# A change to a kernel

A Trainium2 kernel in Tile. Each change is traced through the code before it is run; then its result is given, and at the end why.

## The inputs

From the reference program:

~~~python
kernel_name = 'mk_gps_d1_gnn_r8_cf39e1'
~~~

The reference program's inputs, by name, type and shape:

~~~text
x: float32 [12500, 256]
src: int32 [200000]
dst: int32 [200000]
edge_weight: float32 [200000]
L0_gnn_W: float32 [256, 256]
L0_gnn_b: float32 [256]
L0_mix_Wqkv: float32 [1536, 256]
L0_mix_Wout: float32 [256, 512]
L0_mix_bout: float32 [256]
L0_ffn_gate_w: float32 [256, 8]
L0_ffn_gate_b: float32 [8]
L0_ffn_w1: float32 [8, 256, 1024]
L0_ffn_b1: float32 [8, 1024]
L0_ffn_w2: float32 [8, 1024, 256]
L0_ffn_b2: float32 [8, 256]
~~~

## The kernel

This version passes the check below. Parts that the changes do not touch are left out, as marked.

~~~python
from contextlib import ExitStack
import concourse.bass as bass
import concourse.tile as tile
from concourse import mybir
from concourse.bass import ds
from concourse._compat import with_exitstack
F32 = mybir.dt.float32
BF = mybir.dt.bfloat16
I32 = mybir.dt.int32
AF = mybir.ActivationFunctionType
OP = mybir.AluOpType
AX = mybir.AxisListType
PSUM = bass.MemoryType.PSUM
DRAM = bass.MemoryType.DRAM
Off = bass.IndirectOffsetOnAxis
N, D, NE = 12500, 256, 200000
# ... lines 17 to 23 stand in the diff
NS = NB + NB % 2
EB = 125
EC = NE // EB
# ... lines 27 to 37 stand in the diff
FMAX = 3.4028234663852886e38
MAGIC = 12582912.0
@with_exitstack
def gps_layer(ctx: ExitStack, tc: tile.TileContext, x, src, dst, ew, gW, gb, Wqkv, Wout, bout,
              gate_w, gate_b, w1, b1, w2, b2, out):
    nc = tc.nc
    V, S, G, T, SY = nc.vector, nc.scalar, nc.gpsimd, nc.tensor, nc.sync
    ctx.enter_context(tc.manual_schedule())
    cst = ctx.enter_context(tc.tile_pool(name="cst", bufs=1))
    dram = ctx.enter_context(tc.tile_pool(name="dram", bufs=1, space=DRAM))
# ... lines 48 to 54 stand in the diff
    dif = cst.tile([128, 128], I32, name="dif")
    G.iota(dif, pattern=[[1, 128]], base=0, channel_multiplier=-1)
    ident = cst.tile([128, 128], F32, name="ident")
    V.tensor_scalar(ident, dif, 0.0, None, op0=OP.is_equal)
    identb = cst.tile([128, 128], BF, name="identb")
    V.tensor_copy(identb, ident)
    lows = cst.tile([128, 128], BF, name="lows")
    V.tensor_scalar(lows, dif, 0.0, None, op0=OP.is_gt)
    lowi = cst.tile([128, 128], BF, name="lowi")
    V.tensor_scalar(lowi, dif, 0.0, None, op0=OP.is_ge)
    onesb = cst.tile([128, 128], BF, name="onesb")
    V.memset(onesb, 1.0)
    iof = cst.tile([128, 128], F32, name="iof")
    G.iota(iof, pattern=[[1, 128]], base=0, channel_multiplier=0, allow_small_or_imprecise_dtypes=True)
    iob = cst.tile([128, 128], BF, name="iob")
    V.tensor_copy(iob, iof)
    ut_i = cst.tile([128, CT, CT + 1], I32, name="ut_i")
    G.iota(ut_i, pattern=[[-1, CT], [1, CT + 1]], base=0, channel_multiplier=0)
    U = cst.tile([128, CT, CT + 1], BF, name="U")
    V.tensor_scalar(U, ut_i, 0.0, None, op0=OP.is_gt)
    bias = cst.tile([128, D], F32, name="bias")
    bias2 = cst.tile([128, D], F32, name="bias2")
    SY.dma_start(bias, bcast(gb, 128, D))
    SY.dma_start(bias2, bcast(bout, 128, D))
    V.tensor_add(bias, bias, bias2)
    epsc = cst.tile([128, 1], F32, name="epsc")
    V.memset(epsc, EPS)
    Mw = cst.tile([128, 2, D], F32, name="Mw")
    zr = cst.tile([128, 4096], F32, name="zr")
    G.memset(zr, 0.0)
    def zero_lists():
        flat = L_d.rearrange("a b -> (a b)")
        tot = LRR * 2
        per = tot // 128
        v = flat.rearrange("(p q) -> p q", p=128)
        for q in range(0, per, 4096):
            SY.dma_start(v[:, q:min(per, q + 4096)], zr[:, :min(per, q + 4096) - q])
    wp = ctx.enter_context(tc.tile_pool(name="wp", bufs=1))
    WgT = wp.tile([128, 2, D], F32, name="WgT")
    WkvT = wp.tile([128, 2, 2 * H * DH], F32, name="WkvT")
    WoT = wp.tile([128, 4, D], F32, name="WoT")
    Wq = wp.tile([128, 4, D], F32, name="Wq")
    with tc.tile_pool(name="pw", bufs=2) as pw, tc.tile_pool(name="pwp", bufs=2, space=PSUM) as pwp:
        wg = pw.tile([128, 2, D], F32, name="wg")
        SY.dma_start(wg, gW.rearrange("(a p) c -> p a c", p=128))
        SY.dma_start(Wq, Wqkv[0:512].rearrange("(a p) c -> p a c", p=128))
        wo = pw.tile([128, 2, 512], F32, name="wo")
        SY.dma_start(wo, Wout.rearrange("(a p) c -> p a c", p=128))
        cent = pw.tile([128, 128], F32, name="cent")
        V.tensor_copy(cent, ident)
        for h in range(2):
            hs = slice(h * 64, h * 64 + 64)
            V.tensor_scalar(cent[hs, hs], cent[hs, hs], -1.0 / DH, None, op0=OP.add)
        wkv = pw.tile([128, 8, D], F32, name="wkv")
        SY.dma_start(wkv, Wqkv[512:1536].rearrange("(a p) c -> p a c", p=128))
        for a in range(2):
            p = pwp.tile([128, 2, 128], F32, name="p")
            for c in range(2):
                T.transpose(p[:, c, :], wg[:, a, c * 128:(c + 1) * 128], ident)
            S.activation(WgT[:, :, a * 128:(a + 1) * 128], p, AF.Copy)
        for a in range(4):
            p = pwp.tile([128, 2, 128], F32, name="p")
            for c in range(2):
                T.transpose(p[:, c, :], wo[:, c, a * 128:(a + 1) * 128], ident)
            S.activation(WoT[:, a, :], p.rearrange("p a b -> p (a b)"), AF.Copy)
        for a in range(8):
            p = pwp.tile([128, 2, 128], F32, name="p")
            for c in range(2):
                T.matmul(p[:, c, :], wkv[:, a, c * 128:(c + 1) * 128], cent, start=True, stop=True)
            S.activation(WkvT[:, :, a * 128:(a + 1) * 128], p, AF.Copy)
    ecst = ctx.enter_context(ExitStack())
    ep = ecst.enter_context(tc.tile_pool(name="ep", bufs=1))
    key = ep.tile([EB, EC], F32, name="key")
    sbh = ep.tile([EB, EC], BF, name="sbh")
    wv = ep.tile([EB, EC], F32, name="wv")
    SY.dma_start(wv, ew.rearrange("(p c) -> p c", p=EB))
    with tc.tile_pool(name="ep0", bufs=1) as ep0:
        si = ep0.tile([EB, EC], I32, name="si")
        di = ep0.tile([EB, EC], I32, name="di")
        SY.dma_start(si, src.rearrange("(p c) -> p c", p=EB))
        SY.dma_start(di, dst.rearrange("(p c) -> p c", p=EB))
        sf = ep0.tile([EB, EC], F32, name="sf")
        sb = ep0.tile([EB, EC], F32, name="sb")
        V.tensor_copy(sf, si)
        V.tensor_scalar(sb, sf, 1.0 / B, -(B - 1) / (2 * B), op0=OP.mult, op1=OP.add)
        V.tensor_scalar(sb, sb, MAGIC, None, op0=OP.add)
        V.tensor_scalar(sb, sb, MAGIC, None, op0=OP.subtract)
        V.tensor_copy(sbh, sb)
        V.scalar_tensor_tensor(sf, sb, -float(B), sf, op0=OP.mult, op1=OP.add)
# ... lines 144 to 158 stand in the diff
        def sort_one(c):
            cs = slice(c * CT, (c + 1) * CT)
            O[c] = so.tile([EB, CT, NS], BF, name="O", bufs=4)
            V.tensor_tensor(O[c], iob[:EB, None, :NS].to_broadcast([EB, CT, NS]),
                            sbh[:, cs, None].to_broadcast([EB, CT, NS]), op=OP.is_equal)
        def sort_hot(c):
            pf = sps.tile([NS, CT + 1], F32, name="pf", bufs=2)
            for t in range(CT):
                T.matmul(pf, O[c][:, t, :], U[:EB, t, :], start=(t == 0), stop=(t == CT - 1))
            Of[c] = so.tile([EB, CT, NS], F32, name="Of", bufs=5)
            S.activation(Of[c], O[c], AF.Copy)
# ... lines 170 to 176 stand in the diff
            V.tensor_tensor(cnt[:, 1:2], cnt[:, 1:2], pf[:, CT:CT + 1], op=OP.max)
        def sort_count(c):
            cb[c] = so.tile([EB, CT, NS], BF, name="cb")
            for g in range(4):
                pc = sps.tile([EB, 4, NS], F32, name="pc", bufs=2)
                T.matmul(pc, lows[:EB, :EB], O[c][:, 4 * g:4 * g + 4, :], start=True, stop=False)
                for t in range(4):
                    T.matmul(pc[:, t, :], cc[c][:, 4 * g + t:4 * g + t + 1].to_broadcast([NS, EB]),
                             identb[:NS, :NS], start=False, stop=(t == 3))
                S.activation(cb[c][:, 4 * g:4 * g + 4, :], pc, AF.Copy)
        def sort_rank(c):
            cs = slice(c * CT, (c + 1) * CT)
            V.tensor_tensor(cb[c], cb[c], O.pop(c), op=OP.mult)
            f5 = so.tile([EB, CT, NS // 2], BF, name="f5")
            V.tensor_tensor(f5, cb[c][:, :, :NS // 2], cb[c][:, :, NS // 2:], op=OP.add)
            rk = so.tile([EB, CT], BF, name="rk")
            with nc.allow_low_precision("one term of the sum is not zero"):
                V.tensor_reduce(rk, f5, axis=AX.X, op=OP.add)
            R = so.tile([EB, CT, RC], BF, name="R")
            V.tensor_tensor(R, iob[:EB, None, :RC].to_broadcast([EB, CT, RC]),
                            rk[:, :, None].to_broadcast([EB, CT, RC]), op=OP.is_equal)
            Rm[c] = so.tile([EB, CT, RC, 2], F32, name="Rm", bufs=3)
            G.tensor_tensor(Rm[c][:, :, :, 0], R, key[:, cs, None].to_broadcast([EB, CT, RC]), op=OP.mult)
            G.tensor_tensor(Rm[c][:, :, :, 1], R, wv[:, cs, None].to_broadcast([EB, CT, RC]), op=OP.mult)
        def sort_place(c):
            pm = sps.tile([NS, RC, 2], F32, name="pm")
            for t in range(CT):
                T.matmul(pm, Of[c][:, t, :], Rm[c][:, t], start=(t == 0), stop=(t == CT - 1))
            ms = so.tile([NS, RC, 2], F32, name="ms", bufs=3)
# ... lines 206 to 212 stand in the diff
            for i in range(NCH + 5):
                if 0 <= i - 5 < NCH:
                    sort_store(i - 5, ms.pop(i - 5))
                if i < NCH:
                    sort_one(i)
                if 0 <= i - 1 < NCH:
                    sort_sum(i - 1, pf.pop(i - 1))
                    sort_count(i - 1)
                yield
                if 0 <= i - 4 < NCH:
                    ms[i - 4] = sort_place(i - 4)
                if i < NCH:
                    pf[i] = sort_hot(i)
# ... lines 226 to 278 stand in the diff
        V.tensor_scalar(ov[:, 1:2], cnt[:, 1:2], float(RC), None, op0=OP.is_gt)
        po = sps.tile([2, NS], F32, name="pf", bufs=2)
        T.matmul(po, ov, ident[:NS, :NS], start=True, stop=True)
        o1 = so.tile([2, 1], F32, name="o1")
        V.tensor_reduce(o1, po, axis=AX.X, op=OP.max)
        po2 = sps.tile([1, 2], F32, name="pm")
        T.matmul(po2, o1, ident[:2, :2], start=True, stop=True)
        o2 = so.tile([1, 1], F32, name="o2")
        V.tensor_reduce(o2, po2, axis=AX.X, op=OP.max)
        bad = cst.tile([1, 1], I32, name="bad")
        V.tensor_copy(bad, o2)
    ecst.close()
    badv = nc.values_load(bad[0:1, 0:1], min_val=0, max_val=1)
    with tc.If(badv > 0):
        with tc.tile_pool(name="fb", bufs=1) as fb, tc.tile_pool(name="fbp", bufs=1, space=PSUM) as fbp:
            zero_lists()
            with tc.For_i(0, EC) as i:
                s_i = fb.tile([EB, 1], I32, name="s_i")
                d_i = fb.tile([EB, 1], I32, name="d_i")
                w_i = fb.tile([EB, 1], F32, name="w_i")
                for t, a in ((s_i, src), (d_i, dst), (w_i, ew)):
                    SY.dma_start(t, a.rearrange("(c p) -> c p", p=EB)[ds(i, 1), :].rearrange("c p -> p c"))
                m = fb.tile([EB, D], F32, name="m")
                G.indirect_dma_start(out=m, out_offset=None, in_=z_d[:, :], in_offset=Off(ap=d_i[:, :1], axis=0))
                V.tensor_scalar(m, m, w_i, None, op0=OP.mult)
                s_f = fb.tile([EB, 1], F32, name="s_f")
                V.tensor_copy(s_f, s_i)
                pe = fbp.tile([EB, EB], F32, name="pe")
                T.matmul(pe, s_f.to_broadcast([EB, EB]), ident[:EB, :EB], start=True, stop=True)
                eq = fb.tile([EB, EB], F32, name="eq")
                V.tensor_scalar(eq, pe, s_f, None, op0=OP.is_equal)
                pq = fbp.tile([EB, D], F32, name="pq")
                T.matmul(pq, eq, m, start=True, stop=True)
                low = fb.tile([EB, EB], F32, name="low")
                V.tensor_scalar(low, dif[:EB, :EB], 0.0, None, op0=OP.is_lt)
                V.tensor_tensor(low, low, eq, op=OP.mult)
                du = fb.tile([EB, 1], F32, name="du")
                V.tensor_reduce(du, low, axis=AX.X, op=OP.add)
                V.tensor_scalar(du, du, BIG, None, op0=OP.mult)
                w_x = fb.tile([EB, 1], I32, name="w_x")
                V.tensor_tensor(w_x, du, s_f, op=OP.add)
                cur = fb.tile([EB, D], F32, name="cur")
                G.indirect_dma_start(out=cur, out_offset=None, in_=xr_d[:, :], in_offset=Off(ap=s_i[:, :1], axis=0))
                V.tensor_add(cur, cur, pq)
                G.indirect_dma_start(out=xr_d[:, :], out_offset=Off(ap=w_x[:, :1], axis=0), in_=cur, in_offset=None,
                                     bounds_check=N - 1, oob_is_err=False)
    rcst = ctx.enter_context(ExitStack())
    gp = rcst.enter_context(tc.tile_pool(name="gp", bufs=2))
    ap_ = rcst.enter_context(tc.tile_pool(name="ap_", bufs=2))
    rp = rcst.enter_context(tc.tile_pool(name="rp", bufs=2))
    ps = rcst.enter_context(tc.tile_pool(name="ps", bufs=1, space=PSUM))
    gwt = rp.tile([128, 2, E], F32, name="gwt", bufs=1)
    SY.dma_start(gwt, gate_w.rearrange("(a p) e -> p a e", p=128))
    gbt = rp.tile([128, E], F32, name="gbt", bufs=1)
    SY.dma_start(gbt, bcast(gate_b, 128, E))
    rev = rp.tile([128, E], F32, name="rev", bufs=1)
    V.tensor_scalar(rev, iof[:, :E], -1.0, float(E), op0=OP.mult, op1=OP.add)
    lim = rp.tile([128, E], F32, name="lim", bufs=1)
    V.tensor_scalar(lim, iof[:, :E], float(CAP), float(CAP), op0=OP.mult, op1=OP.add)
    base = rp.tile([128, E], F32, name="base", bufs=1)
    V.tensor_scalar(base, iof[:, :E], float(CAP), -1.0, op0=OP.mult, op1=OP.add)
    tok = rp.tile([128, 1], F32, name="tok", bufs=1)
    G.iota(tok, pattern=[[1, 1]], base=1, channel_multiplier=1, allow_small_or_imprecise_dtypes=True)
# ... lines 342 to 530 stand in the diff
        b1r = xw.tile([E * F // 128, 128], F32, name="b1r", bufs=1)
        SY.dma_start(b1r, b1.rearrange("e (f p) -> (e f) p", p=128))
        pb = xps.tile([128, 512], F32, name="pb", bufs=1)
        T.transpose(pb[:, :64], b1r, ident[:64, :64])
        b1t = xw.tile([128, E, F // 128], F32, name="b1t", bufs=1)
        S.activation(b1t.rearrange("p a b -> p (a b)"), pb[:, :64], AF.Copy)
        b2t = xw.tile([128, E * D], F32, name="b2t", bufs=1)
        SY.dma_start(b2t, bcast(b2, 128, E * D))
        for e in range(E):
            w1t = xw.tile([128, 2, F], F32, name="w1t")
            SY.dma_start(w1t, w1[e].rearrange("(a p) f -> p a f", p=128))
            w2t = xw.tile([128, 8, D], F32, name="w2t")
            SY.dma_start(w2t, w2[e].rearrange("(a p) d -> p a d", p=128))
            for s0 in range(0, CAP, 512):
                ns = min(512, CAP - s0)
                nt = (ns + 127) // 128
                rt = xp.tile([128, 4, RW], F32, name="rt")
                full = ns // 128
                r0 = e * CAP + s0
                if full:
                    SY.dma_start(rt[:, :full], rb_d[r0:r0 + full * 128].rearrange("(a p) c -> p a c", p=128))
                if ns % 128:
                    SY.dma_start(rt[:ns % 128, full], rb_d[r0 + full * 128:r0 + ns])
                xt = xp.tile([128, 2, 512], F32, name="ext")
                for i in range(nt):
                    n = min(128, ns - i * 128)
                    pt = xps.tile([128, 2, 128], F32, name="ept")
                    for c in range(2):
                        T.transpose(pt[:, c, :n], rt[:n, i, c * 128:(c + 1) * 128], ident[:n, :n])
                    S.activation(xt[:, :, i * 128:i * 128 + n], pt[:, :, :n], AF.Copy)
                hT = xp.tile([128, 8, 512], F32, name="hT")
                for f in range(8):
                    ph = xps.tile([128, 512], F32, name="ph")
                    for c in range(2):
                        T.matmul(ph[:, :ns], w1t[:, c, f * 128:(f + 1) * 128], xt[:, c, :ns],
                                 start=(c == 0), stop=(c == 1))
                    S.activation(hT[:, f, :ns], ph[:, :ns], AF.Relu, bias=b1t[:, e, f:f + 1])
                for i in range(nt):
                    n = min(128, ns - i * 128)
                    py = xps.tile([128, D], F32, name="epy")
                    for f in range(8):
                        T.matmul(py[:n], hT[:, f, i * 128:i * 128 + n], w2t[:, f, :], start=(f == 0), stop=(f == 7))
                    y = xp.tile([128, D], F32, name="y")
                    V.tensor_tensor(y[:n], py[:n], b2t[:n, e * D:(e + 1) * D], op=OP.add)
                    V.tensor_scalar(y[:n], y[:n], rt[:n, i, 2 * D:2 * D + 1], None, op0=OP.mult)
                    u = xp.tile([128, D], F32, name="u")
                    V.tensor_scalar(u[:n], y[:n], FMAX, 1.0e4, op0=OP.is_gt, op1=OP.mult)
                    v2 = xp.tile([128, D], F32, name="v2")
                    V.tensor_scalar(v2[:n], y[:n], -FMAX, -1.0e4, op0=OP.is_lt, op1=OP.mult)
                    V.tensor_tensor(u[:n], u[:n], v2[:n], op=OP.add)
                    fin = xp.tile([128, D], I32, name="fin")
                    V.tensor_scalar(fin[:n], y[:n], 0.0, 0.0, op0=OP.mult, op1=OP.is_equal)
                    V.copy_predicated(u[:n], fin[:n], y[:n])
                    V.tensor_tensor(u[:n], u[:n], rt[:n, i, D:2 * D], op=OP.add)
                    ti = xp.tile([128, 1], F32, name="ti")
                    V.tensor_scalar(ti[:n], rt[:n, i, 2 * D + 1:2 * D + 2], 0.0, BIG, op0=OP.is_equal, op1=OP.mult)
                    tj = xp.tile([128, 1], I32, name="tj")
                    V.scalar_tensor_tensor(tj[:n], rt[:n, i, 2 * D + 1:2 * D + 2], -1.0, ti[:n], op0=OP.add,
                                           op1=OP.add)
                    G.indirect_dma_start(out=out, out_offset=Off(ap=tj[:n, :1], axis=0), in_=u[:n], in_offset=None,
                                         bounds_check=N - 1, oob_is_err=False)
_INS = ["x", "src", "dst", "edge_weight", "L0_gnn_W", "L0_gnn_b", "L0_mix_Wqkv", "L0_mix_Wout", "L0_mix_bout",
        "L0_ffn_gate_w", "L0_ffn_gate_b", "L0_ffn_w1", "L0_ffn_b1", "L0_ffn_w2", "L0_ffn_b2"]
def kernel(**inputs):
# ... lines 595 to 599 left out
    for name in _INS:
        a = np.ascontiguousarray(inputs[name])
        arrays[f"in_{name}_dram"] = a
        args.append(nc.dram_tensor(f"in_{name}_dram", a.shape, mybir.dt.from_np(a.dtype), kind="ExternalInput").ap())
    args.append(nc.dram_tensor("out_0_dram", (N, D), F32, kind="ExternalOutput").ap())
# ... lines 605 to 608 left out
~~~

## The check

Each version is built for the chip and then run in the instruction-level simulator with its race detector on. The run must end, and the outputs must be finite and agree with the reference within bounds. A version can fail by a data race, a semaphore race, a deadlock, NaN or inf, wrong values, a read of memory that it has not written, or a refusal by the build. The simulator fills memory that was never written with NaN and refuses most reads of bytes that still belong to an earlier tile. Tile gives a tile its slot at its first write; tiles of one tag take their slots in the order in which the code first writes them, while other ready work may be reordered; a deadlock over slots is found when the kernel is built.

## Change 1, to the kernel above

~~~diff
--- before.py
+++ after.py
@@ -17,7 +17,7 @@
 H, DH = 8, 64
 E, F, CAP = 8, 1024, 1954
 EPS = 1e-5
-B = 122
+B = 116
 NB = -(-N // B)
 NL = N - (NB - 1) * B
 NP = NB * B
@@ -27,11 +27,11 @@
 CT = 16
 NCH = EC // CT
 RC = 48
-TB = 17
+TB = 16
 LCAP = TB * 128
 LROW = LCAP + RC
-LRR = -(-NS * LROW // 64) * 64
-GB = 10
+LRR = -(-NS * LROW // (64 * RC)) * 64 * RC
+GB = 12
 RW = 2 * D + 2
 RBR = -(-E * CAP // 128) * 128
 BIG = 1.0e6
@@ -48,7 +48,7 @@
     z_d = dram.tile([NP, D], F32, name="z_d")
     xr_d = dram.tile([NP, D], F32, name="xr_d")
     xt_d = dram.tile([NB, 128, 2 * B], F32, name="xt_d")
-    L_d = dram.tile([LRR, 2], F32, name="L_d")
+    L_d = dram.tile([LRR // RC, 2 * RC], F32, name="L_d")
     rb_d = dram.tile([RBR, RW], F32, name="rb_d")
     def bcast(ap, p, n, off=0):
         return bass.AP(tensor=ap.tensor, offset=ap.offset + off, ap=[[0, p], [1, n]])
@@ -144,15 +144,17 @@
         V.tensor_copy(key, di)
         V.scalar_tensor_tensor(key, key, 128.0, sf, op0=OP.mult, op1=OP.add)
     zero_lists()
-    rbz = rb_d.rearrange("a b -> (a b)").rearrange("(p q) -> p q", p=128)
-    perz = RBR * RW // 128
-    for q in range(0, perz, 4096):
-        n = min(perz, q + 4096) - q
-        SY.dma_start(rbz[:, q:q + n], zr[:, :n])
+    def zero_rows():
+        v = rb_d.rearrange("a b -> (a b)").rearrange("(p q) -> p q", p=128)
+        per = RBR * RW // 128
+        for q in range(0, per, 4096):
+            n = min(per, q + 4096) - q
+            SY.dma_start(v[:, q:q + n], zr[:, :n])
+            yield
     cnt = cst.tile([NS, 2], F32, name="cnt")
     V.memset(cnt, 0.0)
     lbase = cst.tile([NS, 1], F32, name="lbase")
-    G.iota(lbase, pattern=[[1, 1]], base=0, channel_multiplier=LROW, allow_small_or_imprecise_dtypes=True)
+    G.iota(lbase, pattern=[[1, 1]], base=0, channel_multiplier=2 * LROW, allow_small_or_imprecise_dtypes=True)
     with tc.tile_pool(name="so", bufs=2) as so, tc.tile_pool(name="zp", bufs=2) as zp, \
             tc.tile_pool(name="sps", bufs=1, space=PSUM) as sps:
         O, Of, cc, oi, cb, Rm = {}, {}, {}, {}, {}, {}
@@ -170,7 +172,9 @@
             cc[c] = so.tile([NS, CT], BF, name="cc")
             S.activation(cc[c], pf[:, :CT], AF.Copy)
             oi[c] = so.tile([NS, 1], I32, name="oi", bufs=6)
-            V.scalar_tensor_tensor(oi[c], cnt[:, 0:1], float(LCAP), lbase, op0=OP.min, op1=OP.add)
+            of = so.tile([NS, 1], F32, name="of")
+            V.tensor_scalar(of, cnt[:, 0:1], float(LCAP), 2.0, op0=OP.min, op1=OP.mult)
+            V.tensor_add(oi[c], of, lbase)
             return pf
         def sort_sum(c, pf):
             V.tensor_add(cnt[:, 0:1], cnt[:, 0:1], pf[:, CT:CT + 1])
@@ -206,7 +210,7 @@
             S.activation(ms, pm, AF.Copy)
             return ms
         def sort_store(c, ms):
-            G.indirect_dma_start(out=L_d[:, :], out_offset=Off(ap=oi.pop(c)[:, :1], axis=0),
+            G.indirect_dma_start(out=L_d[:, :], out_offset=Off(ap=oi.pop(c)[:, :1], axis=1),
                                  in_=ms.rearrange("p a b -> p (a b)"), in_offset=None)
         def sort_gen():
             pf, ms = {}, {}
@@ -226,53 +230,78 @@
                 if 0 <= i - 2 < NCH:
                     sort_rank(i - 2)
                 yield
+        def z_load(g, xg):
+            nb = min(4, NB - g)
+            xg[g] = zp.tile([B, 4, D], F32, name="xg", bufs=3)
+            if g + nb < NB:
+                SY.dma_start(xg[g][:, :nb], x[g * B:(g + nb) * B].rearrange("(b p) d -> p b d", p=B))
+                return
+            V.memset(xg[g][:, nb - 1], 0.0)
+            if nb > 1:
+                SY.dma_start(xg[g][:, :nb - 1], x[g * B:(NB - 1) * B].rearrange("(b p) d -> p b d", p=B))
+            SY.dma_start(xg[g][:NL, nb - 1], x[(NB - 1) * B:])
         def z_gen():
-            for g in range(0, NB, 4):
+            xg, mv, rs, xn, zs, pt = {}, {}, {}, {}, {}, {}
+            z_load(0, xg)
+            z_load(4, xg)
+            def stats(g):
                 nb = min(4, NB - g)
-                rows = slice(g * B, (g + nb) * B)
-                xg = zp.tile([B, 4, D], F32, name="xg")
-                if g + nb < NB:
-                    SY.dma_start(xg[:, :nb], x[rows].rearrange("(b p) d -> p b d", p=B))
-                else:
-                    V.memset(xg[:, nb - 1], 0.0)
-                    SY.dma_start(xg[:, :nb - 1], x[g * B:(NB - 1) * B].rearrange("(b p) d -> p b d", p=B))
-                    SY.dma_start(xg[:NL, nb - 1], x[(NB - 1) * B:])
+                if g + 8 < NB:
+                    z_load(g + 8, xg)
                 st = zp.tile([B, 4, 6], F32, name="st")
-                mv = zp.tile([B, 4, 2], F32, name="mv")
+                mv[g] = zp.tile([B, 4, 2], F32, name="mv")
                 for b in range(nb):
-                    V.bn_stats(st[:, b], xg[:, b])
+                    V.bn_stats(st[:, b], xg[g][:, b])
                 for b in range(nb):
-                    V.bn_aggr(mv[:, b], st[:, b])
-                rs = zp.tile([B, 4], F32, name="rs")
-                S.activation(rs[:, :nb], mv[:, :nb, 1], AF.Sqrt, bias=epsc[:B])
-                V.reciprocal(rs[:, :nb], rs[:, :nb])
-                xn = zp.tile([B, 4, D], F32, name="xn")
+                    V.bn_aggr(mv[g][:, b], st[:, b])
+                rs[g] = zp.tile([B, 4], F32, name="rs")
+                S.activation(rs[g][:, :nb], mv[g][:, :nb, 1], AF.Sqrt, bias=epsc[:B])
+            def norm(g):
+                nb = min(4, NB - g)
+                V.reciprocal(rs[g][:, :nb], rs[g][:, :nb])
+                xn[g] = zp.tile([B, 4, D], F32, name="xn")
                 for b in range(nb):
-                    V.tensor_scalar(xn[:, b], xg[:, b], mv[:, b, 0:1], rs[:, b:b + 1],
+                    V.tensor_scalar(xn[g][:, b], xg[g][:, b], mv[g][:, b, 0:1], rs[g][:, b:b + 1],
                                     op0=OP.subtract, op1=OP.mult)
                 xr = zp.tile([B, 4, D], F32, name="xr")
-                G.tensor_tensor(xr[:, :nb], xg[:, :nb], bias[:B, None, :].to_broadcast([B, nb, D]), op=OP.add)
-                SY.dma_start(xr_d[rows].rearrange("(b p) d -> p b d", p=B), xr[:, :nb])
+                G.tensor_tensor(xr[:, :nb], xg.pop(g)[:, :nb], bias[:B, None, :].to_broadcast([B, nb, D]), op=OP.add)
+                SY.dma_start(xr_d[g * B:(g + nb) * B].rearrange("(b p) d -> p b d", p=B), xr[:, :nb])
+                zs[g] = zp.tile([B, 4, D], F32, name="zs")
+            def turn(b):
+                p = sps.tile([128, 2, B], F32, name="pt", bufs=1)
+                for c in range(2):
+                    T.transpose(p[:, c, :], xn[b // 4 * 4][:, b % 4, c * 128:(c + 1) * 128], ident[:B, :B])
+                pt[b] = zp.tile([128, 2, B], F32, name="xt", bufs=3)
+                S.activation(pt[b], p, AF.Copy)
+                SY.dma_start(xt_d[b], pt[b].rearrange("p a b -> p (a b)"))
+            def mul(b):
+                g = b // 4 * 4
+                pz = sps.tile([B, D], F32, name="pz", bufs=1)
+                for c in range(2):
+                    T.matmul(pz, pt[b][:, c, :], WgT[:, c, :], start=(c == 0), stop=(c == 1))
+                S.activation(zs[g][:, b % 4], pz, AF.Copy)
+                if b == NB - 1 or b % 4 == 3:
+                    nb = min(4, NB - g)
+                    SY.dma_start(z_d[g * B:(g + nb) * B].rearrange("(b p) d -> p b d", p=B), zs[g][:, :nb])
+            for i in range(NB + 7):
+                if i % 4 == 0 and i < NB:
+                    stats(i)
+                if i % 4 == 2 and 0 <= i - 2 < NB:
+                    norm(i - 2)
+                if 0 <= i - 6 < NB:
+                    mul(i - 6)
+                if 0 <= i - 5 < NB:
+                    turn(i - 5)
                 yield
-                zs = zp.tile([B, 4, D], F32, name="zs")
-                for b in range(nb):
-                    pt = sps.tile([128, 2, B], F32, name="pt", bufs=1)
-                    for c in range(2):
-                        T.transpose(pt[:, c, :], xn[:, b, c * 128:(c + 1) * 128], ident[:B, :B])
-                    xt = zp.tile([128, 2, B], F32, name="xt", bufs=3)
-                    S.activation(xt, pt, AF.Copy)
-                    SY.dma_start(xt_d[g + b], xt.rearrange("p a b -> p (a b)"))
-                    pz = sps.tile([B, D], F32, name="pz", bufs=2)
-                    for c in range(2):
-                        T.matmul(pz, xt[:, c, :], WgT[:, c, :], start=(c == 0), stop=(c == 1))
-                    S.activation(zs[:, b], pz, AF.Copy)
-                    if b % 2:
-                        yield
-                SY.dma_start(z_d[rows].rearrange("(b p) d -> p b d", p=B), zs[:, :nb])
-        zg = z_gen()
-        for _ in sort_gen():
-            next(zg, None)
+        zg, zrg = z_gen(), zero_rows()
+        for i, _ in enumerate(sort_gen()):
+            if i >= 4:
+                next(zg, None)
+            if i > 40 and i % 4 == 0:
+                next(zrg, None)
         for _ in zg:
+            pass
+        for _ in zrg:
             pass
         ov = so.tile([NS, 2], F32, name="ov")
         V.tensor_scalar(ov[:, 0:1], cnt[:, 0:1], float(LCAP), None, op0=OP.is_gt)
@@ -342,189 +371,295 @@
     there = rp.tile([128, 1], F32, name="there", bufs=1)
     V.tensor_scalar(there, tok, float(NL), None, op0=OP.is_le)
     eb = {}
-    NEB = 56
-    def gather_gen():
-        for q in range(-(-NB // GB)):
-            ng = min(GB, NB - q * GB)
-            mt = gp.tile([128, GB, TB, 2], F32, name="mt")
-            lv = bass.AP(tensor=L_d.tensor, offset=L_d[q * GB * LROW:, :].offset,
-                         ap=[[2 * TB, 128], [2 * LROW, ng], [1, 2 * TB]])
-            SY.dma_start(mt[:, :ng].rearrange("p a b c -> p a (b c)"), lv)
-            ki = gp.tile([128, GB, TB], I32, name="ki")
-            V.tensor_copy(ki[:, :ng], mt[:, :ng, :, 0])
-            dsti = gp.tile([128, GB, TB], I32, name="dsti")
-            V.tensor_scalar(dsti[:, :ng], ki[:, :ng], 7, None, op0=OP.logical_shift_right)
-            V.tensor_scalar(ki[:, :ng], ki[:, :ng], 127, None, op0=OP.bitwise_and)
-            sl = gp.tile([128, GB, TB], F32, name="sl")
-            V.tensor_copy(sl[:, :ng], ki[:, :ng])
-            for j in range(ng):
-                b = q * GB + j
-                xb = gp.tile([B, D], F32, name="xb", bufs=3)
-                SY.dma_start(xb, xr_d[b * B:(b + 1) * B])
-                acc = ps.tile([B, D], F32, name="acc", bufs=2)
-                for t in range(TB):
-                    g = gp.tile([128, D], F32, name="g", bufs=10)
-                    G.indirect_dma_start(out=g, out_offset=None, in_=z_d[:, :],
-                                         in_offset=Off(ap=dsti[:, j, t:t + 1], axis=0))
-                    s1 = gp.tile([128, B], F32, name="s1", bufs=4)
-                    V.tensor_scalar(s1, iof[:, :B], sl[:, j, t:t + 1], mt[:, j, t, 1:2],
-                                    op0=OP.is_equal, op1=OP.mult)
-                    T.matmul(acc, s1, g, start=(t == 0), stop=(t == TB - 1))
-                    yield None
-                eb[b] = gp.tile([B, D], F32, name="eb", bufs=NEB)
-                V.tensor_tensor(eb[b], acc, xb, op=OP.add)
-                yield b
+    NEB = 60
+    NT = NB * TB
+    LEAD = 10
+    mt, dsti, sl, acc, gt, st1 = {}, {}, {}, {}, {}, {}
+    def lists(q):
+        ng = min(GB, NB - q * GB)
+        mt[q] = gp.tile([128, GB, TB, 2], F32, name="mt", bufs=3)
+        lv = bass.AP(tensor=L_d.tensor, offset=L_d.offset + q * GB * LROW * 2,
+                     ap=[[2 * TB, 128], [2 * LROW, ng], [1, 2 * TB]])
+        SY.dma_start(mt[q][:, :ng].rearrange("p a b c -> p a (b c)"), lv)
+        ki = gp.tile([128, GB, TB], I32, name="ki")
+        V.tensor_copy(ki[:, :ng], mt[q][:, :ng, :, 0])
+        dsti[q] = gp.tile([128, GB, TB], I32, name="dsti", bufs=3)
+        V.tensor_scalar(dsti[q][:, :ng], ki[:, :ng], 7, None, op0=OP.logical_shift_right)
+        V.tensor_scalar(ki[:, :ng], ki[:, :ng], 127, None, op0=OP.bitwise_and)
+        sl[q] = gp.tile([128, GB, TB], F32, name="sl", bufs=3)
+        V.tensor_copy(sl[q][:, :ng], ki[:, :ng])
+    def fetch(i):
+        b, t = divmod(i, TB)
+        q, j = divmod(b, GB)
+        gt[i] = gp.tile([128, D], F32, name="g", bufs=LEAD + 2)
+        G.indirect_dma_start(out=gt[i], out_offset=None, in_=z_d[:, :], in_offset=Off(ap=dsti[q][:, j, t:t + 1], axis=0))
+    def select(i):
+        b, t = divmod(i, TB)
+        q, j = divmod(b, GB)
+        st1[i] = gp.tile([128, B], F32, name="s1", bufs=5)
+        V.tensor_scalar(st1[i], iof[:, :B], sl[q][:, j, t:t + 1], mt[q][:, j, t, 1:2], op0=OP.is_equal, op1=OP.mult)
+    xb = {}
+    def add(i):
+        b, t = divmod(i, TB)
+        if t == 0:
+            xb[b] = gp.tile([B, D], F32, name="xb", bufs=3)
+            SY.dma_start(xb[b], xr_d[b * B:(b + 1) * B])
+            acc[b] = ps.tile([B, D], F32, name="acc", bufs=2)
+        T.matmul(acc[b], st1.pop(i), gt.pop(i), start=(t == 0), stop=(t == TB - 1))
+    def keep(b):
+        eb[b] = gp.tile([B, D], F32, name="eb", bufs=NEB)
+        V.tensor_tensor(eb[b], acc.pop(b), xb.pop(b), op=OP.add)
     def attn_gen():
         dots = ps.tile([128, 4, 128], F32, name="dots")
-        for b in range(NB):
-            xt = ap_.tile([128, 2, B], F32, name="axt", bufs=3)
-            SY.dma_start(xt.rearrange("p a b -> p (a b)"), xt_d[b])
-            ss = ap_.tile([B, 16], F32, name="ss")
-            pk = []
-            sq = ap_.tile([B, 16, DH], F32, name="sq")
-            kv = ap_.tile([B, 2, 512], F32, name="kv")
-            for u in range(2):
-                p = ps.tile([B, 512], F32, name="kvp", bufs=2)
-                pk.append(p)
-                for c in range(2):
-                    T.matmul(p, xt[:, c, :], WkvT[:, c, u * 512:(u + 1) * 512], start=(c == 0), stop=(c == 1))
-                S.activation(sq[:, u * 8:u * 8 + 8, :].rearrange("p a b -> p (a b)"), p, AF.Square)
-                if u == 0:
-                    S.activation(kv[:, 0], p, AF.Copy)
-                yield
-            V.tensor_reduce(ss, sq, axis=AX.X, op=OP.add)
-            V.tensor_scalar(ss, ss, 1.0 / DH, EPS, op0=OP.mult, op1=OP.add)
-            V.tensor_tensor(ss[:, :8], ss[:, :8], ss[:, 8:], op=OP.mult)
-            S.activation(ss[:, :8], ss[:, :8], AF.Sqrt)
-            V.reciprocal(ss[:, :8], ss[:, :8])
-            V.tensor_tensor(kv[:, 1].rearrange("p (a b) -> p a b", a=8), pk[1].rearrange("p (a b) -> p a b", a=8),
-                            ss[:, :8, None].to_broadcast([B, 8, DH]), op=OP.mult)
-            yield
-            for h in range(4):
+        xt, sq, kv, ss = {}, {}, {}, {}
+        def load(b):
+            xt[b] = ap_.tile([128, 2, B], F32, name="axt", bufs=4)
+            SY.dma_start(xt[b].rearrange("p a b -> p (a b)"), xt_d[b])
+        def half(b, u):
+            if u == 0:
+                kv[b] = ap_.tile([B, 2, 512], F32, name="kv", bufs=3)
+                sq[b] = ap_.tile([B, 16, DH], F32, name="sq")
+            p = ps.tile([B, 512], F32, name="kvp", bufs=2)
+            for c in range(2):
+                T.matmul(p, xt[b][:, c, :], WkvT[:, c, u * 512:(u + 1) * 512], start=(c == 0), stop=(c == 1))
+            S.activation(sq[b][:, u * 8:u * 8 + 8, :].rearrange("p a b -> p (a b)"), p, AF.Square)
+            S.activation(kv[b][:, u], p, AF.Copy)
+        def var(b):
+            ss[b] = ap_.tile([B, 16], F32, name="ss")
+            V.tensor_reduce(ss[b], sq.pop(b), axis=AX.X, op=OP.add)
+            V.tensor_scalar(ss[b], ss[b], 1.0 / DH, EPS, op0=OP.mult, op1=OP.add)
+            V.tensor_tensor(ss[b][:, :8], ss[b][:, :8], ss[b][:, 8:], op=OP.mult)
+            S.activation(ss[b][:, :8], ss[b][:, :8], AF.Sqrt)
+        def scale(b):
+            s = ss.pop(b)
+            V.reciprocal(s[:, :8], s[:, :8])
+            v = kv[b][:, 1].rearrange("p (a b) -> p a b", a=8)
+            V.tensor_tensor(v, v, s[:, :8, None].to_broadcast([B, 8, DH]), op=OP.mult)
+        def dot(b, hh):
+            for h in hh:
                 hs = slice(h * 128, h * 128 + 128)
-                T.matmul(dots[:, h, :], kv[:, 0, hs], kv[:, 1, hs], start=(b == 0 and h == 0),
+                T.matmul(dots[:, h, :], kv[b][:, 0, hs], kv[b][:, 1, hs], start=(b == 0 and h == 0),
                          stop=(b == NB - 1 and h == 3), skip_group_check=True)
-            yield
+        load(0)
+        load(1)
+        for i in range(NB + 2):
+            if i + 2 < NB:
+                load(i + 2)
+            if i < NB:
+                half(i, 0)
+            yield 1750
+            if 0 <= i - 1 < NB:
+                var(i - 1)
+            yield 0
+            if 0 <= i - 2 < NB:
+                dot(i - 2, (0, 1))
+            yield 440
+            if i < NB:
+                half(i, 1)
+            yield 1750
+            if 0 <= i - 1 < NB:
+                scale(i - 1)
+            yield 0
+            if 0 <= i - 2 < NB:
+                dot(i - 2, (2, 3))
+            yield 440
         db = ap_.tile([128, 4, 128], F32, name="db", bufs=1)
         V.memset(db, 0.0)
         for u in range(2):
             us = slice(u * 64, u * 64 + 64)
             S.activation(db[us, :, us], dots[us, :, us], AF.Copy, scale=1.0 / N)
         Tt = ap_.tile([128, 4, D], F32, name="Tt", bufs=1)
+        yield 0
         for h in range(4):
             p = ps.tile([128, D], F32, name="kvp", bufs=2)
             T.matmul(p, db[:, h, :], Wq[:, h, :], start=True, stop=True)
             S.activation(Tt[:, h, :], p, AF.Copy)
-            yield
+            yield 440
         for c in range(2):
             p = ps.tile([128, D], F32, name="kvp", bufs=2)
             for h in range(4):
                 T.matmul(p, Tt[:, h, c * 128:(c + 1) * 128], WoT[:, h, :], start=(h == 0), stop=(h == 3))
             S.activation(Mw[:, c, :], p, AF.Copy)
-            yield
-    RG = 5
+            yield 1750
+    RG = 4
+    NG = NB // RG
+    assert NG * RG == NB
     def route_gen():
-        for q in range(-(-NB // RG)):
-            nr = min(RG, NB - q * RG)
-            last = (q + 1) * RG >= NB
-            row = rp.tile([B, RG, RW], F32, name="row")
-            st = rp.tile([B, RG, 6], F32, name="rst")
-            mv = rp.tile([B, RG, 2], F32, name="rmv")
-            rs = rp.tile([B, RG], F32, name="rrs")
-            lg = rp.tile([B, RG, E], F32, name="lg")
-            for j in range(nr):
-                b = q * RG + j
-                while b not in eb:
-                    yield False
-                xt = rp.tile([128, 2, B], F32, name="rxt", bufs=3)
-                SY.dma_start(xt.rearrange("p a b -> p (a b)"), xt_d[b])
-                py = ps.tile([B, D], F32, name="py")
-                for c in range(2):
-                    T.matmul(py, xt[:, c, :], Mw[:, c, :], start=(c == 0), stop=(c == 1))
-                V.tensor_tensor(row[:, j, D:2 * D], py, eb.pop(b), op=OP.add)
-                V.bn_stats(st[:, j], row[:, j, D:2 * D])
-                V.bn_aggr(mv[:, j], st[:, j])
-                yield True
-            S.activation(rs[:, :nr], mv[:, :nr, 1], AF.Sqrt, bias=epsc[:B])
-            V.reciprocal(rs[:, :nr], rs[:, :nr])
-            for j in range(nr):
+        A = {}
+        def bc(a):
+            return a[:, :, None].to_broadcast([B, RG, E])
+        def bce(a):
+            return a[:B, None, :].to_broadcast([B, RG, E])
+        def load(b):
+            A["xt", b] = rp.tile([128, 2, B], F32, name="rxt", bufs=5)
+            SY.dma_start(A["xt", b].rearrange("p a b -> p (a b)"), xt_d[b])
+        def mix(b):
+            q, j = divmod(b, RG)
+            if j == 0:
+                A["row", q] = rp.tile([B, RG, RW], F32, name="row", bufs=4)
+                A["mv", q] = rp.tile([B, RG, 2], F32, name="rmv", bufs=3)
+            row = A["row", q]
+            if b + 2 < NB:
+                load(b + 2)
+            py = ps.tile([B, D], F32, name="kvp", bufs=2)
+            xt = A.pop(("xt", b))
+            for c in range(2):
+                T.matmul(py, xt[:, c, :], Mw[:, c, :], start=(c == 0), stop=(c == 1))
+            A["py", b] = py
+        def stat(b):
+            q, j = divmod(b, RG)
+            row = A["row", q]
+            V.tensor_tensor(row[:, j, D:2 * D], A.pop(("py", b)), eb.pop(b), op=OP.add)
+            st = rp.tile([B, 6], F32, name="rst")
+            V.bn_stats(st, row[:, j, D:2 * D])
+            V.bn_aggr(A["mv", q][:, j], st)
+            if j == RG - 1:
+                A["rs", q] = rp.tile([B, RG], F32, name="rrs")
+                S.activation(A["rs", q], A["mv", q][:, :, 1], AF.Sqrt, bias=epsc[:B])
+                if q < NG - 1:
+                    SY.dma_start(out[q * RG * B:(q + 1) * RG * B].rearrange("(b p) d -> p b d", p=B),
+                                 row[:, :, D:2 * D])
+                else:
+                    SY.dma_start(out[q * RG * B:(NB - 1) * B].rearrange("(b p) d -> p b d", p=B),
+                                 row[:, :RG - 1, D:2 * D])
+                    SY.dma_start(out[(NB - 1) * B:], row[:NL, RG - 1, D:2 * D])
+        def norm(q):
+            rs, mv, row = A.pop(("rs", q)), A.pop(("mv", q)), A["row", q]
+            V.reciprocal(rs, rs)
+            for j in range(RG):
                 V.tensor_scalar(row[:, j, :D], row[:, j, D:2 * D], mv[:, j, 0:1], rs[:, j:j + 1],
                                 op0=OP.subtract, op1=OP.mult)
-                pt = ps.tile([128, 2, B], F32, name="py")
-                for c in range(2):
-                    T.transpose(pt[:, c, :], row[:, j, c * 128:(c + 1) * 128], ident[:B, :B])
-                lt = rp.tile([128, 2, B], F32, name="lt")
-                S.activation(lt, pt, AF.Copy)
-                pl = ps.tile([B, E], F32, name="pl")
-                for c in range(2):
-                    T.matmul(pl, lt[:, c, :], gwt[:, c, :], start=(c == 0), stop=(c == 1))
-                V.tensor_tensor(lg[:, j], pl, gbt[:B], op=OP.add)
-                yield True
-            nf = nr - 1 if last else nr
-            SY.dma_start(out[q * RG * B:(q * RG + nf) * B].rearrange("(b p) d -> p b d", p=B), row[:, :nf, D:2 * D])
-            if last:
-                SY.dma_start(out[(NB - 1) * B:], row[:NL, nf, D:2 * D])
-                if nr < RG:
-                    V.memset(lg[:, nr:], 0.0)
+        def turn(q, j):
+            p = ps.tile([128, 2, B], F32, name="pt")
+            for c in range(2):
+                T.transpose(p[:, c, :], A["row", q][:, j, c * 128:(c + 1) * 128], ident[:B, :B])
+            A["lt", q, j] = rp.tile([128, 2, B], F32, name="lt", bufs=3)
+            S.activation(A["lt", q, j], p, AF.Copy)
+        def logit(q, j):
+            if j == 0:
+                A["pl", q] = ps.tile([B, RG + 1, E], F32, name="pl")
+            lt = A.pop(("lt", q, j))
+            for c in range(2):
+                T.matmul(A["pl", q][:, j], lt[:, c, :], gwt[:, c, :], start=(c == 0), stop=(c == 1))
+        def soft(q):
+            lg = A["lg", q] = rp.tile([B, RG, E], F32, name="lg", bufs=3)
+            V.tensor_tensor(lg, A.pop(("pl", q))[:, :RG], bce(gbt), op=OP.add)
             m = rp.tile([B, RG], F32, name="m")
-            t3 = rp.tile([B, RG, E], F32, name="t3")
-            oh = rp.tile([B, RG, E], F32, name="oh")
-            ohb = rp.tile([B, 2 * RG + 1, E], BF, name="ohb")
-            sm = rp.tile([B, RG], F32, name="sm")
-            pr = row[:, :, 2 * D]
-            def bc(a):
-                return a[:, :, None].to_broadcast([B, RG, E])
-            def bce(a):
-                return a[:B, None, :].to_broadcast([B, RG, E])
             V.tensor_reduce(m, lg, axis=AX.X, op=OP.max)
             V.tensor_tensor(lg, lg, bc(m), op=OP.subtract)
             S.activation(lg, lg, AF.Exp)
+        def pick(q):
+            lg, row = A.pop(("lg", q)), A["row", q]
+            pr = row[:, :, 2 * D]
+            sm = rp.tile([B, RG], F32, name="sm")
+            t3 = rp.tile([B, RG, E], F32, name="t3")
             V.tensor_reduce(sm, lg, axis=AX.X, op=OP.add)
             V.reciprocal(sm, sm)
             V.tensor_tensor(lg, lg, bc(sm), op=OP.mult)
             V.tensor_reduce(pr, lg, axis=AX.X, op=OP.max)
             V.tensor_tensor(t3, lg, bc(pr), op=OP.is_equal)
             V.tensor_tensor(t3, t3, bce(rev), op=OP.mult)
-            V.tensor_reduce(m, t3, axis=AX.X, op=OP.max)
-            V.tensor_tensor(oh, bce(rev), bc(m), op=OP.is_equal)
-            if last:
-                V.tensor_scalar(oh[:, nf], oh[:, nf], there[:B], None, op0=OP.mult)
-                if nr < RG:
-                    V.memset(oh[:, nr:], 0.0)
+            V.tensor_reduce(sm, t3, axis=AX.X, op=OP.max)
+            oh = A["oh", q] = rp.tile([B, RG, E], F32, name="oh", bufs=3)
+            V.tensor_tensor(oh, bce(rev), bc(sm), op=OP.is_equal)
+            if q == NG - 1:
+                V.tensor_scalar(oh[:, RG - 1], oh[:, RG - 1], there[:B], None, op0=OP.mult)
+            ohb = A["ohb", q] = rp.tile([B, 2 * RG + 1, E], BF, name="ohb")
             V.memset(ohb, 0.0)
             V.tensor_copy(ohb[:, RG:2 * RG], oh)
-            yield True
-            pp = ps.tile([B, RG + 1, E], F32, name="pl")
+        def place(q):
+            ohb = A.pop(("ohb", q))
+            pp = A["pp", q] = ps.tile([B, RG + 1, E], F32, name="pl")
             T.matmul(pp, lowi[:B, :B], ohb[:, RG:], start=True, stop=False)
             for d in range(1, RG + 1):
                 T.matmul(pp, onesb[:B, :B], ohb[:, RG - d:2 * RG + 1 - d], start=False, stop=(d == RG))
+        def slot(q):
+            pp, oh, row = A.pop(("pp", q)), A.pop(("oh", q)), A["row", q]
+            t3 = rp.tile([B, RG, E], F32, name="t4")
+            s = rp.tile([B, RG], F32, name="rsl")
+            m = rp.tile([B, RG], F32, name="rsm")
             V.tensor_tensor(t3, pp[:, :RG], bce(base), op=OP.add)
             V.tensor_tensor(base[:B], base[:B], pp[:, RG], op=OP.add)
             V.tensor_tensor(t3, t3, oh, op=OP.mult)
-            sl = rp.tile([B, RG], F32, name="rsl")
-            V.tensor_reduce(sl, t3, axis=AX.X, op=OP.add)
+            V.tensor_reduce(s, t3, axis=AX.X, op=OP.add)
             V.tensor_tensor(t3, oh, bce(lim), op=OP.mult)
             V.tensor_reduce(m, t3, axis=AX.X, op=OP.add)
-            V.tensor_tensor(m, sl, m, op=OP.is_ge)
-            si = rp.tile([B, RG], I32, name="rsi")
-            V.scalar_tensor_tensor(si, m, BIG, sl, op0=OP.mult, op1=OP.add)
-            for j in range(nr):
+            V.tensor_tensor(m, s, m, op=OP.is_ge)
+            si = A["si", q] = rp.tile([B, RG], I32, name="rsi", bufs=3)
+            V.scalar_tensor_tensor(si, m, BIG, s, op0=OP.mult, op1=OP.add)
+            for j in range(RG):
                 V.tensor_scalar(row[:, j, 2 * D + 1:2 * D + 2], tok[:B], float((q * RG + j) * B), None, op0=OP.add)
-            for j in range(nr):
-                G.indirect_dma_start(out=rb_d[:, :], out_offset=Off(ap=si[:, j:j + 1], axis=0), in_=row[:, j],
-                                     in_offset=None, bounds_check=E * CAP - 1, oob_is_err=False)
-            yield True
+        def send(q, j):
+            G.indirect_dma_start(out=rb_d[:, :], out_offset=Off(ap=A["si", q][:, j:j + 1], axis=0),
+                                 in_=A["row", q][:, j], in_offset=None, bounds_check=E * CAP - 1, oob_is_err=False)
+        load(0)
+        load(1)
+        for i in range(NG + 4):
+            def ok(k):
+                return 0 <= i - k < NG
+            for j in range(RG):
+                b = i * RG + j
+                while b < NB and b not in eb:
+                    yield None
+                if ok(0):
+                    mix(b)
+                    yield 870
+                if ok(1):
+                    if j == 0:
+                        norm(i - 1)
+                        yield 0
+                    turn(i - 1, j)
+                    yield 300
+                if ok(3):
+                    send(i - 3, j)
+                if ok(0):
+                    stat(b)
+                    yield 0
+                if ok(2):
+                    if j == 0:
+                        soft(i - 2)
+                    if j == 1:
+                        pick(i - 2)
+                    if j == 2:
+                        place(i - 2)
+                    if j == 3:
+                        slot(i - 2)
+                    yield 100
+                if ok(1):
+                    logit(i - 1, j)
+                    yield 60
     ag, rg = attn_gen(), route_gen()
-    attn_done = False
-    for b in gather_gen():
-        if not attn_done:
-            attn_done = next(ag, "end") == "end"
-        else:
-            next(rg, None)
-    for _ in ag:
-        pass
-    for _ in rg:
-        pass
+    bg = ag
+    SLOT, OWN = 1040, 435
+    credit = 0
+    lists(0)
+    for i in range(min(LEAD, NT)):
+        fetch(i)
+    select(0)
+    select(1)
+    for i in range(NT):
+        if i % (GB * TB) == GB * TB // 2 and i // (GB * TB) + 1 < -(-NB // GB):
+            lists(i // (GB * TB) + 1)
+        if i + LEAD < NT:
+            fetch(i + LEAD)
+        if i + 2 < NT:
+            select(i + 2)
+        add(i)
+        if i % TB == 1 and i > TB:
+            keep(i // TB - 1)
+        credit = min(credit + SLOT - OWN, 2000)
+        while credit > 0 and bg is not None:
+            c = next(bg, "end")
+            if c == "end":
+                bg = rg if bg is ag else None
+            elif c is None:
+                break
+            else:
+                credit -= c
+    keep(NB - 1)
+    for bg in (ag, rg):
+        for _ in bg:
+            pass
     rcst.close()
     with tc.tile_pool(name="xw", bufs=2) as xw, tc.tile_pool(name="xp", bufs=2) as xp, \
             tc.tile_pool(name="xps", bufs=2, space=PSUM) as xps:
~~~

### Trace

**Step 1. The diff, hunk by hunk.**
- Constants: `B` 122→116, `TB` 17→16, `GB` 10→12. This gives NB = 108, NL = 12500−107·116 = 88, NP = 12528, NS = 108, LCAP = 2048, LROW = 2096, LRR = 74·3072 = 227328.
- `L_d` becomes [4736, 96].
- Zeroing of `rb_d` becomes the generator `zero_rows`.
- `lbase` is scaled by 2, `of` is new, and `oi` becomes an element index.
- `sort_store` uses `axis=1`.
- `z_gen` is pipelined: `xg` bufs 3, PSUM `pz` bufs 2→1.
- The gather is rewritten as `lists`/`fetch`/`select`/`add`/`keep`, with dicts and new bufs.
- `attn_gen` is split into stages: `kv` bufs 3, `axt` bufs 4.
- `route_gen` is a five-stage pipeline with RG = 4: `row` bufs 4, PSUM tags `kvp`, `pt` and `pl` from pool `ps` (bufs=1).
- The driver works by credit.

**Step 2. Block index.** Does the rounding still give s//116? For s = 116k+r, `sb` before rounding is k + r/116 − 115/232. At r = 0 the fraction is −0.4957 and at r = 115 it is +0.4957, so it rounds to k. `key` stays below 12500·128 = 1.6 M, exact in fp32.

**Step 3. List addresses.** The largest start is 107·4192 + 4096 = 452640, and with 96 elements the end is 452736. `L_d` holds 4736·96 = 454656, so it fits. With `axis=1` the index counts single elements, which matches `channel_multiplier=2 * LROW` and the factor 2.0 in `of`. `zero_lists` covers 454656/128 = 3552 per partition in one DMA. The reader uses [[32,128],[4192,ng],[1,32]] from q·12·4192; 128·32 = 4096 = 2·LCAP, so both sides use one layout. How the builder treats an axis-1 index above 96 is not printed; the arithmetic is right.

**Step 4. zero_rows.** RBR·RW/128 = 123·514 = 63222, so 16 pieces. `sort_gen` yields 210 times; i = 44, 48, …, 208 gives 42 calls, and `for _ in zrg` drains any rest. Every piece is issued before `route_gen` exists, and `rb_d` is a tracked tile.

**Step 5. z_gen slots.** Is `xg` with 3 slots enough? Trip 0 holds groups 0, 4 and 8. `stats(4)` at i = 4 loads 12, after `norm(0)` at i = 2 made the last read of group 0. Last: `stats(96)` loads 104, with the memset of row 3, then three blocks, then 88 rows. `xn[g]` is written at i = g+2 and last read by `turn(g+3)` at g+8; its slot returns at g+10. `zs` is first written at g+6 and stored at g+9. `mul(107)` falls at i = 113, inside range(115). PSUM is pf 2, pc 2 (1728 bytes each), pm, pt and pz, 7 banks. Each `pz` is copied out before the next, so one slot suffices.

**Step 6. Gather.** `fetch(i+10)` precedes `add(i)`, so 11 `g` tiles are live against 12. `s1` has 3 live against 5. `lists(q+1)` runs at i = 192q+96, ahead of the first fetch from it at 192q+182. `keep(b−1)` runs at i%16 == 1, while `acc` holds b−1 and b in 2 slots; `acc[b+1]` comes later. These queues advance.

**Step 7. eb against the credit.** Attention costs 4380 per trip, 110 trips, about 482000 credits. At 605 per slot that is about 800 slots, or 50 blocks, below NEB = 60. Routing costs about 1330 per block against 9680 earned per block, so `eb` drains afterwards.

**Step 8. SBUF in the gather phase, in bytes.** Limit about 208 KiB.
- `cst` 25056 and `wp` 18432.
- `gp`: mt 4608, ki 1536, dsti 2304, sl 2304, g 12288, s1 2400, xb 3072, eb 61440, together 89952.
- `ap_`: 3712+12288+8192+128+2048+4096 = 30464.
- `rp`: row 32896, rxt 4640, lt 2784, the rest about 2430, together about 42750.

The sum is about 206660, which fits. PSUM: acc 2, dots 1, kvp 2, pt 1, pl 1, that is 7 banks.

**Step 9. Attention slots.** `half(i,0)` takes `kv[i]` while `dot(i-2)` is still to come: i−2, i−1 and i are live, 3 of 3. `sq[i-1]` is read by `var(i-1)` with `sq[i]` live, 2 of 2. Both hold.

**Step 10. Routing, row.** `row[i]` is first written in `stat` at j = 0. `row[i-4]` had its last `send` in trip i−1, so 4 slots do.

**Step 11. Routing, tag `pl`.** Two kinds of tile share it: `A["pl", q] = ps.tile([B, RG + 1, E], F32, name="pl")` in `logit` at j = 0, and `pp = A["pp", q] = ps.tile([B, RG + 1, E], F32, name="pl")` in `place`. Neither passes bufs and the pool says `bufs=1`, so there is one slot. Can their lifetimes overlap? By hand:
- i = 1: `logit(0,0..3)` fills pl[0].
- i = 2, j = 0: `soft(0)` reads pl[0] and ends it; then `logit(1,0)` makes the first write of pl[1], which takes the slot.
- i = 2, j = 1: `pick(0)`, then `logit(1,1)` into pl[1].
- i = 2, j = 2: `place(0)` makes the first write of pp[0] and needs the slot held by pl[1].
- pl[1] still has `logit(1,2)` (later in this j), `logit(1,3)` (j = 3) and `soft(1)` (i = 3, j = 0) ahead.

So the matmul of `place(0)` on TensorE waits for a release that depends on two TensorE matmuls behind it and on a VectorE read behind `slot(0)`, which itself needs pp[0]. The Trainium skill's TensorE page states that matmuls start and complete in program order; only LDWEIGHTS is pulled ahead. A cycle results.

**Step 12. Could reordering dissolve it?** The kernel enters `tc.manual_schedule()`, so issue order appears to be the order written. Free reordering could move `logit(1,2)`, `logit(1,3)` and `soft(1)` ahead of `place(0)`, but the code order puts `place(0)` first, and `slot(0)` before `soft(1)` on VectorE. The removed code had the same shared tag, but there `pl` was added into `lg` before `pp` was written, so the tiles never overlapped. The new pipeline overlaps groups q and q+1 on that one slot.

**Step 13. The other route tags.** `kvp`: `py[b]` is read by `stat(b)` before the next `mix`, 2 slots. `pt` is copied at once in `turn`. `lt` and `si` are short-lived. No second cycle appears.

**Step 14. Weighing.** Addresses, space, gather and attention hold up. The `axis=1` index is a small risk. The single `pl` slot is a fault met in the third routing trip on every ordered schedule, independent of data. The forecast is a slot deadlock, found at the build at `place(0)` against the open pl[1].

Verdict before the run: it deadlocks (chance of passing: 7 in 100).

### Result

The version deadlocked.

~~~text
DeadlockException: Deadlock detected!
Tile pl_20158 (needed by I-20159, InstMatmult from kernel.py::573) is waiting for a slot of tag 'pl' (without tag= or offset=, a tile's tag is its name) of pool 'ps' (bufs=1); all of that tag's slots are held by pl_20083.
Tile g_20222 (needed by I-20225, InstDMACopy from kernel.py::395) is waiting for a slot of tag 'g' (without tag= or offset=, a tile's tag is its name) of pool 'gp' (bufs=12); all of that tag's slots are held by g_19979, g_20005, g_20014, g_20042, g_20049, g_20076, g_20091, g_20103, g_20135, g_20147, g_20171, g_20183.
If the tiles on a line above must be live at the same time, raise bufs= for their tag or give some of them another tag.
  line 740, in kernel: with tile.TileContext(nc) as tc:
~~~

## Trying a fix

Step 11 found this fault: pl_20158 is the pp tile of `place`, held off by pl_20083, the open tile of `logit`, with one slot in pool ps. The g_20222 line follows from the stalled TensorE queue. The pp tile needs a slot of its own.

~~~diff
--- before.py
+++ after.py
@@ -570,5 +570,5 @@
         def place(q):
             ohb = A.pop(("ohb", q))
-            pp = A["pp", q] = ps.tile([B, RG + 1, E], F32, name="pl")
+            pp = A["pp", q] = ps.tile([B, RG + 1, E], F32, name="pp")
             T.matmul(pp, lowi[:B, :B], ohb[:, RG:], start=True, stop=False)
             for d in range(1, RG + 1):
~~~

With its own tag, each pp tile lives from `place` to `slot` in one trip, and each pl tile ends at `soft`, just before the next `logit` opens one. One slot then serves each tag. PSUM becomes acc 2, dots 1, kvp 2, pt 1, pl 1, pp 1: exactly 8 banks. SBUF does not change. The remaining risk is a fault that the deadlock hid, chiefly the axis-1 scatter, whose arithmetic holds. Chance of passing: 86 in 100.

The patched version passed the check.

The run confirms that a separate tag for `pp` removes the slot cycle and that no fault behind it shows in the check; the patched version was not run on a chip. The patch cures the fault and keeps every pipeline stage. It gives up the last free PSUM bank. The code also shows another place to mend: `bufs=2` at both `pl` calls, at the same cost in banks.

## Why change 1 failed

The deciding rule comes from the message and the code: with `bufs=1`, tiles of one tag cannot be live together, whatever variables hold them. Before the change, the loop over `j` read each `pl` into `lg` before `pp` was first written, and `pp` was read before the next group's `pl`. The shared name was therefore safe there.

On a chip. The build stops while the instructions are being ordered, so no program exists and nothing reaches a chip.

The trace in hindsight. Step 11 decided it: the trip-by-trip listing of the `pl` tag finds pl[1] open when `place(0)` needs the slot.

One detail there is false: "two TensorE matmuls behind it". `logit(1, 2)` and `logit(1, 3)` each loop over two values of c, so four matmuls lie behind. Step 1's "five-stage pipeline" also counts one too many: `route_gen` uses only the offsets `ok(0)` to `ok(3)`, four stages, and nothing in the forecast rests on that number.

Step 12 rests partly on a guess about `tc.manual_schedule()` ("appears to be"); the message confirms the wait without it.

Step 3 left the `axis=1` index above 96 open; the patched version keeps those lines and passes, so the check accepts them. The `g` line in the message does not contradict step 6, whose 11 live tiles assume that `add` advances.

To carry over. When a serial loop is turned into a pipeline over groups, list every tile that shares a tag, by stage and trip, and check that the number live at once, including two differently named variables under one name, does not exceed `bufs`. Where it does, the first write of the next tile waits for the last use of an older one; this is a deadlock if that use is itself held behind the waiting write, as it is here, and otherwise only a wait.
